# A change to a kernel

A Trainium2 kernel in raw Bass. Each change is traced through the code before it is run; then its result is given, and at the end why.

## The inputs

From the reference program:

~~~python
kernel_name = 'mk_decoder_preln_d2_seqx_r4_e1f229'
~~~

The reference program's inputs, by name, type and shape:

~~~text
x: float32 [8, 512, 256]
ctx_1024: float32 [8, 64, 256]
mask_Bx1xSxS2_bk1: bool [8, 1, 512, 64]
L0_attn_w_q: float32 [256, 1024]
L0_attn_w_k: float32 [256, 1024]
L0_attn_w_v: float32 [256, 1024]
L0_attn_w_proj: float32 [1024, 256]
L0_attn_b_proj: float32 [256]
L0_attn_ln_gamma: float32 [256]
L0_attn_ln_beta: float32 [256]
L0_xattn_Wq: float32 [256, 256]
L0_xattn_bq: float32 [256]
L0_xattn_Wk: float32 [256, 256]
L0_xattn_bk: float32 [256]
L0_xattn_Wv: float32 [256, 256]
L0_xattn_bv: float32 [256]
L0_ffn_W1: float32 [8, 1024, 256]
L0_ffn_b1: float32 [8, 1024]
L0_ffn_W2: float32 [8, 256, 1024]
L0_ffn_b2: float32 [8, 256]
L1_attn_gate_norm_w: float32 [256]
L1_attn_gate_in_norm_w: float32 [256]
L1_attn_gate_w: float32 [8, 256]
L1_attn_gp_norm_w: float32 [8, 256]
L1_attn_gp_w: float32 [8, 1024, 256]
L1_attn_dp_norm_w: float32 [8, 512]
L1_attn_dp_w: float32 [8, 256, 512]
L1_xattn_Wq: float32 [256, 256]
L1_xattn_bq: float32 [256]
L1_xattn_Wk: float32 [256, 256]
L1_xattn_bk: float32 [256]
L1_xattn_Wv: float32 [256, 256]
L1_xattn_bv: float32 [256]
L1_xattn_Wo: float32 [256, 256]
L1_xattn_bo: float32 [256]
L1_ffn_w1: float32 [1024, 256]
L1_ffn_b1: float32 [1024]
L1_ffn_w2: float32 [256, 1024]
L1_ffn_b2: float32 [256]
~~~

## The kernel

This version passes the check below. Parts that the changes do not touch are left out, as marked.

~~~python
from contextlib import ExitStack
import numpy as np
import concourse.bass as bass
from concourse import mybir
F32 = mybir.dt.float32
F16 = mybir.dt.float16
BF16 = mybir.dt.bfloat16
I32 = mybir.dt.int32
U32 = mybir.dt.uint32
U8 = mybir.dt.uint8
ALU = mybir.AluOpType
ACT = mybir.ActivationFunctionType
# ... lines 13 to 16 left out
P = 128
B, S, D = 8, 512, 256
TT = S // P
NT = B * TT
DC = D // P
SK = 64
# ... lines 23 to 27 left out
        self.X = self.sb("X", [P, NT + TT, D], F32)
# ... lines 29 to 31 left out
        self.row_stats, self.mean_var = self.sb("row_stats", [P, NT, 6], F32), self.sb("mean_var", [P, NT, 2], F32)
        self.ps = ctx.enter_context(nc.psum_tensor("ps", [P, 8, 512], F32))
    def sb(self, name, shape, dt, ctx=None):
        return (ctx or self.ctx).enter_context(self.nc.sbuf_tensor(name, shape, dt))
    def sem(self, name, ctx=None):
        return (ctx or self.ctx).enter_context(self.nc.semaphore(name))
def row_statistics(core, n):
    core.nc.vector.bn_stats(core.row_stats[:, n, :], core.X[:, n, :])
# ... lines 40 to 46 left out
    def __init__(self, core, ctx, tag, eps, tiles=TT):
        self.core, self.eps = core, eps
        self.stats = core.sb(f"{tag}_stats", [P, tiles, 6], F32, ctx)
        self.mean_var = core.sb(f"{tag}_mean_var", [P, tiles, 2], F32, ctx)
        self.var = core.sb(f"{tag}_var", [P, tiles], F32, ctx)
        self.half = core.sb(f"{tag}_half", [P, tiles], F32, ctx)
        self.rstd = core.sb(f"{tag}_rstd", [P, tiles], F32, ctx)
        self.tmp = core.sb(f"{tag}_tmp", [P, tiles], F32, ctx)
    def statistics(self, dve, rows):
        nc = self.core.nc
        for t in range(TT):
            nc.vector.bn_stats(self.stats[:, t, :], rows(t))
        dve.drain()
        for t in range(TT):
            nc.vector.bn_aggr(self.mean_var[:, t, :], self.stats[:, t, :])
        dve.drain()
    def inverse_root(self, dve, steps=range(3)):
        nc = self.core.nc
        if 0 in steps:
            nc.vector.tensor_scalar(self.var[:], self.mean_var[:, :, 1], self.eps, None, ALU.add)
            dve.drain()
        rsqrt(nc, dve, self.rstd[:], self.var[:], self.half[:], self.tmp[:], steps)
    def normalise(self, nc, t, out, row):
        return nc.vector.tensor_scalar(out, row, self.mean_var[:, t, 0:1], self.rstd[:, t:t + 1],
                                       ALU.subtract, ALU.mult)
def rsqrt(nc, dve, out, value, half, tmp, steps=range(3)):
# ... lines 73 to 95 left out
        self.core, self.n = core, n
# ... lines 97 to 101 left out
    def turn(self, pe, column):
        nc, ident = self.core.nc, self.core.ident
        pe.wait_ge(self.ready, 1)
        pe.sem_inc(self.ready, -1)
        nc.tensor.transpose(self.columns, column, ident[:]).then_inc(self.turned, 1)
# ... lines 107 to 145 left out
def self_attention(core, x, w_q, w_k, w_v, w_proj, b_proj, gamma, beta):
    nc, X, ps, ident = core.nc, core.X, core.ps, core.ident
    H, HD = 16, 64
    HH = H * HD
    HC = HH // P
    KT = TT
    HALF = S // 2
    QB = S // HD
    ROWS_UP, PROD_DOWN = 2.0 ** 8, 2.0 ** -16
    TOP_DOWN = 2.0 ** -15
    PROBS_UP = 8 * float(np.log(2.0))
    with ExitStack() as ctx:
        sb = lambda name, shape, dt=F32: core.sb(f"a_{name}", shape, dt, ctx)
        sem = lambda name: core.sem(f"a_{name}", ctx)
# ... lines 160 to 162 left out
        bias, gam, bet = (sb(n, [P, D]) for n in ("bias", "gam", "bet"))
# ... lines 164 to 166 left out
        ln = LayerNorm(core, ctx, "a_ln", 1e-5)
# ... lines 168 to 171 left out
        xn = sb("xn", [P, TT, D])
        xnT = sb("xnT", [P, 2, DC, S], F16)
# ... lines 174 to 211 left out
        ROW, ST, AV, JOB = 0, 2, 5, 6
# ... lines 213 to 215 left out
        TURN = {(2 * c + 3) % H: c for c in range(HC)}
        VALUES = {1: (1, 0), 3: (1, 1), 5: (1, 2), 7: (1, 3), 12: (0, 0), 13: (0, 1), 14: (0, 2), 15: (0, 3)}
        TURN_ROWS = 11
        NEXT = 12
# ... lines 220 to 231 left out
        with nc.Block() as block:
# ... lines 233 to 303 left out
                def project(half, t, bank):
                    if t == 0:
                        pe.wait_ge(oT_made, HC // 2)
                        pe.sem_inc(oT_made, -(HC // 2))
                    take(bank)
                    for c in range(half * HC // 2, (half + 1) * HC // 2):
                        last = nc.tensor.matmul(ps[:, JOB + bank, 0:D], oT[:, c, t * P:(t + 1) * P], wp[:, c, :],
                                                start=(c % (HC // 2) == 0), stop=(c % (HC // 2) == HC // 2 - 1))
                    last.then_inc(proj_full, 1)
                def rows(c, pair):
                    s = c % 2
                    if pair == 0:
                        pe.wait_ge(qd_loaded[s], 16 * 2)
                        pe.sem_inc(qd_loaded[s], -(16 * 2))
                    pe.wait_ge(row_taken, 1)
                    pe.sem_inc(row_taken, -1)
                    for j in (2 * pair, 2 * pair + 1):
                        last = nc.tensor.matmul(ps[:, ROW + j % 2, :], qd[:, s, j, :], qk[:, s, K_HI, :], start=True, stop=True)
                    last.then_inc(row_full, 1)
# ... lines 323 to 433 left out
            def _(act):
                def rows_out(c, bank):
                    act.wait_ge(job_act, 1)
                    act.sem_inc(job_act, -1)
                    nc.scalar.activation(xnT[:, 0, c, :], ps[:, JOB + bank, :], ACT.Copy, scale=ROWS_UP).then_inc(job_hi, 1)
                def product_out(q_or_k, c, bank):
                    act.wait_ge(job_act, 1)
                    act.sem_inc(job_act, -1)
                    nc.scalar.activation(qk[:, c % 2, (Q_HI, K_HI)[q_or_k], :], ps[:, JOB + bank, :], ACT.Copy,
                                         scale=PROD_DOWN).then_inc(job_hi, 1)
                def values_out(half, t, bank):
                    act.wait_ge(job_act, 1)
                    act.sem_inc(job_act, -1)
                    nc.scalar.activation(v_hi[:, t, half * 8:(half + 1) * 8, 0:HD],
                                         ps[:, JOB + bank, :].rearrange("p (h d) -> p h d", d=HD), ACT.Copy,
                                         scale=PROD_DOWN).then_inc(job_hi, 1)
# ... lines 450 to 454 left out
                def powers(h, k):
# ... lines 456 to 459 left out
                    nc.scalar.activation(probs[:, h % 2, k, :], scores, ACT.Exp, bias=probs_up[:],
                                         scale=s_scale[:]).then_inc(st_taken, 1)
                    if k % 2:
                        act.drain().then_inc((probs_ready, probs_ready_pool)[k // 2], 1)
                def normalise(b, tiles):
                    if 0 in tiles:
                        act.wait_ge(xn_free, 1)
                        act.sem_inc(xn_free, -1)
                    for t in tiles:
                        n = (b - 1) * TT + t
                        nc.scalar.activation(xn[:, t, :], X[:, b * TT + t, :], ACT.Identity, scale=ln_x.rstd[:, n:n + 1],
                                             bias=x_shift[:, n:n + 1])
                    if TT - 1 in tiles:
                        act.drain().then_inc(xn_rows, 1)
                        act.drain().then_inc(xn_kept, 1)
# ... lines 475 to 509 left out
                for i, w in enumerate((wq, wk, wv)):
                    nc.scalar.activation(w[:, 0].rearrange("p c n -> p (c n)"), w_in[i], ACT.Copy,
                                         scale=up[:, i:i + 1].bitcast(F32)).then_inc(w_hi, 1)
# ... lines 513 to 524 left out
                def normalise(b, tiles):
                    for t in tiles:
                        ln.normalise(nc, t, xn[:, t, :], X[:, b * TT + t, :])
# ... lines 528 to 724 left out
            def _(pool):
                each = lambda vec: vec[:].unsqueeze(1).broadcast_to([P, TT // 2, D])
                halves = (slice(0, TT // 2), slice(TT // 2, TT))
                def base(half):
# ... lines 729 to 733 left out
                    tiles = halves[half]
# ... lines 735 to 767 left out
                def newton(norm, seeded, steps):
# ... lines 769 to 771 left out
                    for _ in steps:
# ... lines 773 to 778 left out
                        nc.gpsimd.tensor_tensor(norm.rstd[:], norm.tmp[:], norm.rstd[:], ALU.mult)
# ... lines 780 to 807 left out
class LookAhead:
    def __init__(self, core, ctx, tag, bank):
        self.core, self.bank = core, bank
        self.ln = LayerNorm(core, ctx, f"{tag}_ln", 1e-5)
        self.xn = core.sb(f"{tag}_xn", [P, TT, D], F32, ctx)
        self.xnT = core.sb(f"{tag}_xnT", [P, DC, S], F32, ctx)
        self.rows_made = core.sem(f"{tag}_rows_made", ctx)
        self.turned = core.sem(f"{tag}_turned", ctx)
        self.turned_out = core.sem(f"{tag}_turned_out", ctx)
    def rows(self, dve, b):
        ln, X = self.ln, self.core.X
        ln.statistics(dve, lambda t: X[:, b * TT + t, :])
        ln.inverse_root(dve)
        self.normalise(dve, b)
    def normalise(self, dve, b):
        for t in range(TT):
            self.ln.normalise(self.core.nc, t, self.xn[:, t, :], self.core.X[:, b * TT + t, :])
        dve.drain().then_inc(self.rows_made, 1)
    def turn(self, pe):
        pe.wait_ge(self.rows_made, 1)
        pe.sem_inc(self.rows_made, -1)
        for c in range(DC):
            if c:
                pe.wait_ge(self.turned_out, 1)
                pe.sem_inc(self.turned_out, -1)
# ... lines 833 to 851 stand in the diff
    def __init__(self, core, ctx):
        self.u = core.sb("gate_u", [P, NT, D], F32, ctx)
        self.logits = core.sb("gate_logits", [P, NT, self.E], F32, ctx)
def middle(core, gate, context, w_q, b_q, w_k, b_k, w_v, b_v, w_1, b_1, w_2, b_2, gate_norm, gate_in_norm, gate_w):
    nc, X, ps, ident, ident16 = core.nc, core.X, core.ps, core.ident, core.ident16
# ... lines 857 to 859 left out
    FC = F // P
    BANKS, EARLY = 8, 6
    E = gate.E
    NORMS, ROWS, SQUARES, QUANTISE, GATES = 1, 2, 3, 4, 5
    GATE_STEPS = GATES
    ps16 = lambda i: ps[:, i, :].bitcast(BF16)
    with ExitStack() as ctx:
        sb = lambda name, shape, dt=F32: core.sb(f"c_{name}", shape, dt, ctx)
        sbf = lambda name, shape, dt=F32: core.sb(f"f_{name}", shape, dt, ctx)
        sem = lambda name: core.sem(f"c_{name}", ctx)
        lasting = lambda name: core.sem(f"c_{name}")
        ln = LayerNorm(core, ctx, "c_ln", 1e-5, NT)
        shift = sb("shift", [P, NT])
        xn, xnT = sb("xn", [P, TT, D]), sb("xnT", [P, DC, S])
# ... lines 874 to 877 left out
        bq_col, bk_col = sb("bq_col", [P, DC]), sb("bk_col", [P, DC])
# ... lines 879 to 886 left out
        f_shift = sbf("shift", [P, TT])
        f_xn, f_xnT = sbf("xn", [P, TT, D]), sbf("xnT", [P, DC, S])
# ... lines 889 to 893 left out
        bias = sbf("bias", [P, 2, DC])
        outT = sbf("outT", [P, DC, S])
        sbg = lambda name, shape, dt=F32: core.sb(f"gate_{name}", shape, dt, ctx)
        mean_var = core.mean_var
        first, first_half, first_tmp, first_root = (sbg(n, [P, 3, TT]) for n in ("first", "first_half", "first_tmp", "first_root"))
# ... lines 899 to 924 left out
        normed, rows_made, rows_turned, rows_out = (sem(n) for n in ("normed", "rows_made", "rows_turned", "rows_out"))
# ... lines 926 to 961 left out
        with nc.Block() as block:
# ... lines 963 to 999 left out
            def _(pe):
# ... lines 1001 to 1007 left out
                def rows(b, c, bank):
                    if c == 0:
                        pe.wait_ge(rows_made, 1)
                        pe.sem_inc(rows_made, -1)
                    take(bank)
                    turn_rows(lambda t: xn[:, t, c * P:(c + 1) * P], bank, rows_turned)
# ... lines 1014 to 1020 left out
                def scores(b, bank):
                    pe.wait_ge(rows_out, DC)
                    pe.sem_inc(rows_out, -DC)
                    take(bank)
                    for t in range(TT):
                        dst = ps[:, bank, t * SK:(t + 1) * SK]
                        for c in range(DC):
                            nc.tensor.matmul(dst, xnT[:, c, t * P:(t + 1) * P], wk_all[:, c, b * SK:(b + 1) * SK],
                                             start=(c == 0), stop=False)
                        last = nc.tensor.matmul(dst, core.ones_row[:], bk_row[0:1, b * SK:(b + 1) * SK], start=False, stop=True)
                    last.then_inc(sc_full, 1)
# ... lines 1032 to 1039 left out
                def values(b, i):
# ... lines 1041 to 1084 left out
                def outputs(b, m):
# ... lines 1086 to 1237 left out
            def _(act):
                def early_out(dst, src, job, column=None):
# ... lines 1240 to 1243 left out
                    else:
                        nc.scalar.activation(dst, src, ACT.Identity, bias=column).then_inc(free[early_bank[job]], 1)
                    act.drain().then_inc(pre_out, 1)
                def normalise(b):
                    for t in range(TT):
                        n = b * TT + t
                        nc.scalar.activation(xn[:, t, :], X[:, n, :], ACT.Identity, scale=ln.rstd[:, n:n + 1], bias=shift[:, n:n + 1])
                    act.drain().then_inc(rows_made, 1)
# ... lines 1252 to 1258 left out
                def rows_turned_out(c, bank):
                    act.wait_ge(rows_turned, 1)
                    act.sem_inc(rows_turned, -1)
                    nc.scalar.activation(xnT[:, c, :], ps[:, bank, :], ACT.Copy).then_inc(free[bank], 1)
# ... lines 1263 to 1290 left out
                def pair_turned(g, m):
# ... lines 1292 to 1295 left out
                    nc.scalar.activation(bias[:, g % 2, m:m + 1], ps[:, bank, D:D + 1], ACT.Identity,
                                         bias=b2_col[:, g * DC + m:g * DC + m + 1]).then_inc(free[bank], 1)
# ... lines 1298 to 1307 left out
                def outputs_out(b, m):
                    bank = bank_of["outT", b, m]
                    act.wait_ge(outT_full, 1)
                    act.sem_inc(outT_full, -1)
                    nc.scalar.activation(outT[:, m, :], ps[:, bank, :], ACT.Identity, bias=bias[:, b % 2, m:m + 1]).then_inc(free[bank], 1)
                    act.drain().then_inc(outT_out, 1)
# ... lines 1314 to 1324 left out
                def quantise(b):
# ... lines 1326 to 1331 left out
                    nc.scalar.activation(g_r[:].rearrange("p t d -> p (t d)"), a.rearrange("p t d -> p (t d)"), ACT.Identity,
                                         bias=minus_up[:])
# ... lines 1334 to 1400 left out
            def _(dve):
                def statistics(b):
                    for n in range(b * TT, (b + 1) * TT):
                        nc.vector.bn_stats(ln.stats[:, n, :], X[:, n, :])
                def less_maximum(bank):
                    dve.wait_ge(sc_full, 1)
                    dve.sem_inc(sc_full, -1)
                    rows = ps[:, bank, 0:TT * SK].rearrange("p (t k) -> p t k", k=SK)
# ... lines 1409 to 1584 left out
                for b in range(B + GATE_STEPS):
                    if b + 1 < B:
                        less_maximum(bank_of["scores", b + 1])
# ... lines 1588 to 1602 left out
def quantise_rows(nc, dve, rows, peak, step, per_step, scale_tile):
    nc.vector.tensor_reduce(peak, rows, AX.X, ALU.max, apply_absolute_value=True)
# ... lines 1605 to 1616 left out
class Routes:
    def __init__(self, core, ctx):
        self.core = core
        self.K = 2
        self.ROWS = NT * P
        self.outbox = core.nc.dram_tensor("expert_out", (self.ROWS + 1, D), F32, kind="Internal").ap()
        self.slot = core.sb("m_slot", [P, self.K, NT + 2 * TT], U32, ctx)
        self.share = core.sb("m_share", [P, self.K, NT + 2 * TT], F32, ctx)
    def prepare(self, ctx):
        self.got = self.core.sb("b_got", [P, self.K, TT, D], F32, ctx)
        self.slot_now = self.core.sb("b_slot_now", [P, self.K, TT], U32, ctx)
        self.fetched = [[self.core.sem(f"b_fetched{i}{t}") for t in range(TT)] for i in range(self.K)]
        self.used = self.core.sem("b_used", ctx)
    def choose(self, pool, b, first=False):
        if not first:
            pool.wait_ge(self.used, self.K * TT)
# ... lines 1633 to 1647 stand in the diff
                self.core.nc.vector.scalar_tensor_tensor(
                    out=row, in0=self.got[:, i, t, :], scalar=self.share[:, i, bass.ds(b * TT + t, 1)], in1=row,
                    op0=ALU.mult, op1=ALU.add).then_inc(self.used, 1)
            dve.drain()
    def leave(self, dve):
        for t in range(TT):
            for i in range(self.K):
                dve.wait_ge(self.fetched[i][t], 16 * (B + 2))
def experts(core, routes, gate, up_norm, up_w, down_norm, down_w):
    nc, X, ps, ident, ident16 = core.nc, core.X, core.ps, core.ident, core.ident16
    E, I, K = 8, 512, 2
    ROOM = min(int(I * 1.5), NT * P // E)
    ROWS = E * ROOM
    assert K == routes.K and ROWS == routes.ROWS
    slot, share, outbox = routes.slot, routes.share, routes.outbox
    RT = ROOM // P
# ... lines 1664 to 1668 left out
    with ExitStack() as outer:
# ... lines 1670 to 1672 left out
        with ExitStack() as ctx:
# ... lines 1674 to 1688 left out
            kept_r = [sb(f"kept{i}", [P, NT, E]) for i in range(K)]
# ... lines 1690 to 1693 left out
            before = sb("before", [P, NT, E])
# ... lines 1695 to 1704 left out
            with nc.Block() as block:
# ... lines 1706 to 1723 left out
                def _(pool):
# ... lines 1725 to 1739 left out
                    pool.wait_ge(sent, 16 * K * NT)
                @block.scalar
                def _(act):
# ... lines 1743 to 1753 left out
                    def turned_out(e):
# ... lines 1755 to 1768 left out
                def _(pe):
# ... lines 1770 to 1778 left out
                    def turn():
# ... lines 1780 to 1901 left out
        with ExitStack() as ctx:
# ... lines 1903 to 1908 left out
            value, half, tmp, rstd, peak, per_step = (sb(n, [P, RT]) for n in ("value", "half", "tmp", "rstd", "peak", "per_step"))
# ... lines 1910 to 1924 left out
            with nc.Block() as block:
# ... lines 1926 to 1956 left out
                def _(act):
                    def whole(out, rows, ready, done):
                        act.wait_ge(ready, 1)
                        act.sem_inc(ready, -1)
                        nc.scalar.activation(out.rearrange("p t n -> p (t n)"), rows.rearrange("p t n -> p (t n)"), ACT.Identity,
                                             bias=minus_round[:]).then_inc(done, 1)
# ... lines 1963 to 1967 left out
                    def gate(j, t):
                        act.wait_ge(g_full, 1)
                        act.sem_inc(g_full, -1)
                        nc.scalar.activation(gated[:, t % 2, :], ps[:, G + 2 * (t % 2), :], ACT.Silu,
                                             scale=step[:, j, t:t + 1]).then_inc(gated_made, 1)
# ... lines 1973 to 1983 left out
                    def results(j):
                        act.wait_ge(c_stored, 16)
                        act.sem_inc(c_stored, -16)
                        for i in range(2):
                            act.wait_ge(c_full, 1)
                            act.sem_inc(c_full, -1)
                            for t in (2 * i, 2 * i + 1):
                                nc.scalar.activation(c_out[:, t, :], ps[:, R2T + i, (t % 2) * D:(t % 2 + 1) * D], ACT.Copy,
                                                     scale=h_step[:, j, t:t + 1]).then_inc(c_made, 1)
# ... lines 1993 to 2089 left out
                def _(dve):
                    def mean_of(e, i):
                        return w_mean[:, bass.ds(e, 1), i]
                    def rows(e, j):
                        dve.wait_ge(x_loaded[j], 16)
                        dve.sem_inc(x_loaded[j], -16)
                        for t in range(RT):
                            nc.vector.tensor_tensor(a[:, t, :], x_in[:, j, t, :], up_n[:, e, :], ALU.mult)
                        dve.drain().then_inc(x_used, 1)
                        quantise_rows(nc, dve, a[:], peak[:], step[:, j], per_step[:],
                                      lambda t: (a[:, t, :], per_step[:, t:t + 1]))
                        nc.vector.tensor_scalar(step[:, j], step[:, j], mean_of(e, 0), None, ALU.mult)
                        dve.drain().then_inc(a_round, 1)
# ... lines 2103 to 2109 left out
                    def hidden_rows(e, j):
# ... lines 2111 to 2115 left out
                        for t in range(RT):
                            nc.vector.scalar_tensor_tensor(out=h[:, j, t, :], in0=h[:, j, t, :], scalar=rstd[:, t:t + 1],
# ... lines 2118 to 2123 left out
                    def expert(e, j, last):
                        hidden(j, 0)
                        hidden(j, 1)
                        if not last:
                            rows(e + 1, (j + 1) % 2)
# ... lines 2129 to 2133 left out
                    rows(0, 0)
                    dve.wait_ge(down_loaded, 16)
                    with dve.Fori(0, E // 2 - 1) as pair:
# ... lines 2137 to 2140 left out
def masked_attention(core, routes, next_weights, context, mask, w_q, b_q, w_k, b_k, w_v, b_v, w_o, b_o):
    nc, X, ps, ident = core.nc, core.X, core.ps, core.ident
    H = 16
    HD = D // H
# ... lines 2145 to 2148 left out
    with ExitStack() as ctx:
        sb = lambda name, shape, dt=F32: core.sb(f"x_{name}", shape, dt, ctx)
        sem = lambda name: core.sem(f"x_{name}", ctx)
        lasting = lambda name: core.sem(f"x_{name}")
        ahead = LookAhead(core, ctx, "x", 7)
        routes.prepare(ctx)
        w = sb("w", [P, 4, DC, D])
        c_rows, cT = sb("c_rows", [P, CT, D]), sb("cT", [P, DC, KEYS])
        bq_col, bk_col = sb("bq_col", [P, DC]), sb("bk_col", [P, DC])
# ... lines 2158 to 2165 left out
        qT = sb("qT", [P, DC, S])
# ... lines 2167 to 2169 left out
        o, oT = sb("o", [P, D]), sb("oT", [P, DC, P])
        kv_loaded, loaded, made = lasting("kv_loaded"), lasting("loaded"), sem("made")
# ... lines 2172 to 2182 stand in the diff
            def _(sp):
                def load_w(i, done):
# ... lines 2185 to 2194 left out
                load_column(bq_col, b_q, loaded)
# ... lines 2196 to 2202 left out
            def _(pool):
# ... lines 2204 to 2211 left out
                                            pattern=[[width, n]], channel_multiplier=-1)
                    pool.drain()
# ... lines 2214 to 2226 stand in the diff
                    nc.gpsimd.tensor_tensor(s[:, t % 2], s[:, t % 2], top[:, t % 2].unsqueeze(2).broadcast_to([P, H, SK]),
                                            ALU.subtract).then_inc(less_top, 1)
                pool.wait_ge(loaded, 16 * LOADS)
                add_bias(0)
# ... lines 2231 to 2248 stand in the diff
                for c in range(DC):
                    for t in range(CT):
# ... lines 2251 to 2265 left out
                        last.then_inc(v_full, 1)
                pe.wait_ge(pre_out, DC)
# ... lines 2268 to 2274 stand in the diff
                    for c in range(DC):
                        last = nc.tensor.matmul(ps[:, SC + c, :], qT[:, c, t * P:(t + 1) * P],
                                                k_blocks[:, c, :, bass.ds(b * SK, SK)], start=True, stop=True)
                    last.then_inc(sc_full, 1)
# ... lines 2279 to 2285 left out
                def values(b):
                    pe.wait_ge(pT_out, 1)
                    pe.sem_inc(pT_out, -1)
                    for c in range(PC):
                        last = nc.tensor.matmul(ps[:, AV, c * (2 * HD + 2):(c + 1) * (2 * HD + 2)], pT[:, c, :],
                                                v_blocks[:, b, c, :], start=True, stop=True)
                    last.then_inc(av_full, 1)
                def turn_outputs():
                    pe.wait_ge(o_made, 1)
                    pe.sem_inc(o_made, -1)
                    for c in range(DC):
                        last = nc.tensor.transpose(ps[:, OT, c * P:(c + 1) * P], o[:, c * P:(c + 1) * P], ident[:])
                    last.then_inc(oT_full, 1)
# ... lines 2299 to 2361 stand in the diff
                pe.sem_inc(v_out, -(B // 2))
                scores(0, 0)
# ... lines 2364 to 2373 stand in the diff
            def _(act):
                act.wait_ge(kv_loaded, 16 * KV_LOADS)
# ... lines 2376 to 2379 left out
                for m in range(DC):
                    act.wait_ge(pre_full, 1)
                    act.sem_inc(pre_full, -1)
                    nc.scalar.activation(kT[:, m, :], ps[:, m, :], ACT.Identity, bias=bk_col[:, m:m + 1]).then_inc(pre_out, 1)
# ... lines 2384 to 2390 stand in the diff
                    flat = s[:, t % 2].rearrange("p h k -> p (h k)")
                    nc.scalar.activation(flat, flat, ACT.Exp).then_inc(powers, 1)
                def outputs_out():
# ... lines 2394 to 2416 stand in the diff
                for c in range(DC):
                    for h in range(HPC):
                        last = nc.scalar.activation(k_blocks[:, c, h, :], kT[:, c, :], ACT.Copy, scale=own_head[:, h:h + 1])
                last.then_inc(blocks_made, 1)
                ahead.turn_out(act)
# ... lines 2422 to 2432 stand in the diff
                routes.add(dve, 0)
                ahead.rows(dve, 0)
                dve.drain().then_inc(rows_kept, 1)
# ... lines 2436 to 2445 left out
                for j in range(2):
                    for b in range(B):
                        nc.vector.tensor_scalar(v_blocks[:, b, :, j * HD:(j + 1) * HD], halves[:, b, :, j, :], own_half[:, j:j + 1],
                                                None, ALU.mult)
                    nc.vector.tensor_scalar(v_blocks[:, :, :, 2 * HD + j], v_blocks[:, :, :, 2 * HD + j], own_half[:, j:j + 1],
# ... lines 2451 to 2461 stand in the diff
                    nc.vector.scalar_tensor_tensor(
                        out=s[:, t % 2], in0=ps[:, SC:SC + 2, :].rearrange("p b (h k) -> p (b h) k", k=SK),
                        scalar=HD ** -0.5, in1=low[:, bass.ds(b * TT + t, 1), :].broadcast_to([P, H, SK]),
                        op0=ALU.mult, op1=ALU.add).then_inc(sc_taken, 1)
                    dve.drain()
                    nc.vector.tensor_reduce(top[:, t % 2], s[:, t % 2], AX.X, ALU.max).then_inc(top_made, 1)
                def outputs():
                    dve.wait_ge(av_full, 1)
                    dve.sem_inc(av_full, -1)
                    heads = ps[:, AV, 0:PC * (2 * HD + 2)].rearrange("p (c n) -> p c n", c=PC)
                    nc.vector.reciprocal(inv[:], heads[:, :, 2 * HD:])
                    dve.drain()
                    nc.vector.tensor_tensor(o[:].rearrange("p (c j d) -> p c j d", j=2, d=HD),
                                            heads[:, :, 0:2 * HD].rearrange("p c (j d) -> p c j d", d=HD),
                                            inv[:].unsqueeze(3).broadcast_to([P, PC, 2, HD]), ALU.mult).then_inc(o_made, 1)
                def add_x(b, t):
# ... lines 2478 to 2514 stand in the diff
    FC = F // P
# ... lines 2516 to 2528 left out
def quantised_pair(core, weights, result):
    nc, X, ps, ident, ident16 = core.nc, core.X, core.ps, core.ident, core.ident16
    F, FC = weights.F, weights.FC
# ... lines 2532 to 2535 left out
    with ExitStack() as ctx:
        sb = lambda name, shape, dt=F32: core.sb(f"q_{name}", shape, dt, ctx)
        sem = lambda name: core.sem(f"q_{name}", ctx)
        mean_var = core.mean_var
        value, half, newton, rstd, row_shift = (sb(n, [P, NT]) for n in ("value", "half", "newton", "rstd", "row_shift"))
        xn = sb("xn", [P, 2, TT, D])
# ... lines 2542 to 2552 left out
        hb, scale, shift = sb("hb", [P, FC]), sb("scale", [P, FC]), sb("shift", [P, FC])
# ... lines 2554 to 2556 left out
        normed, rows_dve, rows_act, rows_used = sem("normed"), sem("rows_dve"), sem("rows_act"), sem("rows_used")
# ... lines 2558 to 2561 left out
        turned, turned_out = sem("turned"), sem("turned_out")
# ... lines 2563 to 2569 left out
        ROWS, TURN, OUT, BACK = 4, 2, 4, 6
        BACK_AT = 2
        with nc.Block() as block:
            @block.sync
            def _(sp):
                rows = result.rearrange("b s d -> (b s) d").rearrange("(t p) d -> p t d", p=P)
                for b in range(B):
                    sp.wait_ge(rows_done, 1)
                    sp.sem_inc(rows_done, -1)
                    sp.dma_start(rows[:, b * TT:(b + 1) * TT, :], X[:, b * TT:(b + 1) * TT, :]).then_inc(stored, 16)
                sp.wait_ge(stored, 16 * B)
            @block.tensor
            def _(pe):
                def turn_rows(b):
# ... lines 2584 to 2588 left out
                    for c in range(DC):
                        pe.wait_ge(turned_out, 1)
                        pe.sem_inc(turned_out, -1)
# ... lines 2592 to 2619 left out
                def outputs(b, n):
# ... lines 2621 to 2646 left out
                pe.sem_inc(turned_out, 2 * DC)
# ... lines 2648 to 2669 left out
                pe.wait_ge(turned_out, 2 * DC)
                pe.sem_inc(turned_out, -(2 * DC))
# ... lines 2672 to 2701 left out
            def _(act):
                def whole(w, per, w8, n, done):
# ... lines 2704 to 2706 left out
                    nc.scalar.activation(w8[:].rearrange("p c n -> p (c n)"), w[:].rearrange("p c n -> p (c n)"), ACT.Identity,
                                         bias=minus_up[:])
                    act.drain().then_inc(done, 1)
                def last_tile(b):
                    t = TT - 1
                    n = b * TT + t
                    if b >= 2:
                        act.wait_ge(rows_used, 1)
                        act.sem_inc(rows_used, -1)
# ... lines 2716 to 2718 left out
                def rows_out(b):
                    for c in range(DC):
                        act.wait_ge(turned, 1)
                        act.sem_inc(turned, -1)
                        nc.scalar.activation(xT[:, c, b * S:(b + 1) * S], ps[:, ROWS + 2 * (b % 2) + c, :], ACT.Copy).then_inc(turned_out, 1)
# ... lines 2724 to 2762 left out
                def hidden_out(c):
                    act.wait_ge(h_full, 1)
                    act.sem_inc(h_full, -1)
                    nc.scalar.activation(z[:, c % 4, :], ps[:, c % 4, :], ACT.Relu, scale=scale[:, c:c + 1],
                                         bias=shift[:, c:c + 1]).then_inc(z_made, 1)
                def outputs_out():
                    act.wait_ge(out_full, 1)
                    act.sem_inc(out_full, -1)
                    nc.scalar.activation(outT[:, 0, :], ps[:, OUT, :], ACT.Identity, scale=unit2[:, 0:1], bias=b2_col[:, 0:1]).then_inc(out_taken, 1)
                    act.drain().then_inc(outT_act, 1)
# ... lines 2773 to 2782 left out
            def _(dve):
# ... lines 2784 to 2816 left out
                for b in range(B):
                    rows_peak(b)
                    if b + 2 < B:
                        dve.drain().then_inc(rows_used, 1)
# ... lines 2821 to 2880 left out
                def outputs_out():
                    dve.wait_ge(out_full_dve, 1)
                    dve.sem_inc(out_full_dve, -1)
                    nc.vector.tensor_scalar(outT[:, 1, :], ps[:, OUT + 1, :], unit2[:, 1:2], b2_col[:, 1:2], ALU.mult, ALU.add).then_inc(out_taken, 1)
                    dve.drain().then_inc(outT_dve, 1)
                def add_x(b):
                    for i in range(2):
                        dve.wait_ge(back_full, 1)
                        dve.sem_inc(back_full, -1)
                        seq = X[:, b * TT + 2 * i:b * TT + 2 * i + 2, :]
                        nc.vector.tensor_tensor(seq, ps[:, BACK + i, :].rearrange("p (j d) -> p j d", d=D), seq,
                                                ALU.add).then_inc(back_taken, 1)
                    dve.drain().then_inc(rows_done, 1)
# ... lines 2894 to 2905 left out
        core = Core(nc, ctx)
# ... lines 2907 to 2909 left out
        routes = Routes(core, ctx)
# ... lines 2911 to 2935 left out
~~~

## The check

Each version is built for the chip and then run in the instruction-level simulator with its race detector on. The run must end, and the outputs must be finite and agree with the reference within bounds. A version can fail by a data race, a semaphore race, a deadlock, NaN or inf, wrong values, a read of memory that it has not written, or a refusal by the build. The simulator fills memory that was never written with NaN and refuses most reads of bytes that still belong to an earlier tile.

## Change 1, to the kernel above

~~~diff
--- before.py
+++ after.py
@@ -833,19 +833,19 @@
             self.turn_chunk(c)
         pe.wait_ge(self.turned_out, 1)
         pe.sem_inc(self.turned_out, -1)
-    def turn_chunk(self, c):
-        nc, ps = self.core.nc, self.core.ps
+    def turn_chunk(self, c, bank=None):
+        nc, ps, bank = self.core.nc, self.core.ps, self.bank if bank is None else bank
         for t in range(TT):
-            last = nc.tensor.transpose(ps[:, self.bank, t * P:(t + 1) * P],
+            last = nc.tensor.transpose(ps[:, bank, t * P:(t + 1) * P],
                                        self.xn[:, t, c * P:(c + 1) * P], self.core.ident[:])
         last.then_inc(self.turned, 1)
     def turn_out(self, act):
         for c in range(DC):
             self.chunk_out(act, c)
-    def chunk_out(self, act, c):
+    def chunk_out(self, act, c, bank=None):
         act.wait_ge(self.turned, 1)
         act.sem_inc(self.turned, -1)
-        self.core.nc.scalar.activation(self.xnT[:, c, :], self.core.ps[:, self.bank, :],
+        self.core.nc.scalar.activation(self.xnT[:, c, :], self.core.ps[:, self.bank if bank is None else bank, :],
                                        ACT.Copy).then_inc(self.turned_out, 1)
 class GateRows:
     E = 8
@@ -1633,15 +1633,15 @@
             pool.sem_inc(self.used, -(self.K * TT))
         self.core.nc.gpsimd.tensor_copy(self.slot_now[:], self.slot[:, :, bass.ds(b * TT, TT)])
         pool.drain()
-    def fetch(self, pool, tiles):
-        for t in tiles:
-            for i in range(self.K):
+    def fetch(self, pool, choices):
+        for i in choices:
+            for t in range(TT):
                 self.core.nc.gpsimd.indirect_dma_start(
                     out=self.got[:, i, t, :], out_offset=None, in_=self.outbox,
                     in_offset=bass.IndirectOffsetOnAxis(ap=self.slot_now[:, i, t:t + 1], axis=0),
                     bounds_check=self.ROWS, oob_is_err=False).then_inc(self.fetched[i][t], 16)
-    def add(self, dve, b):
-        for i in range(self.K):
+    def add(self, dve, b, choices=range(2)):
+        for i in choices:
             for t in range(TT):
                 row = self.core.X[:, b * TT + t, :]
                 dve.wait_ge(self.fetched[i][t], b * 16 + 16)
@@ -2172,11 +2172,14 @@
         pre_full, pre_out, blocks_made = sem("pre_full"), sem("pre_out"), sem("blocks_made")
         v_full, v_out = sem("v_full"), sem("v_out")
         q_full, q_out = sem("q_full"), sem("q_out")
-        rows_kept, rows_used, bias_added = sem("rows_kept"), sem("rows_used"), sem("bias_added")
+        rows_kept, bias_added = sem("rows_kept"), sem("bias_added")
+        shift = sb("shift", [P, TT])
+        root_made, root_used = sem("root_made"), sem("root_used")
         sc_full, sc_taken, top_made, less_top, powers = (sem(n) for n in ("sc_full", "sc_taken", "top_made", "less_top", "powers"))
         pT_full, pT_out, av_full, o_made = (sem(n) for n in ("pT_full", "pT_out", "av_full", "o_made"))
         oT_full, oT_out, out_full, out_done = (sem(n) for n in ("oT_full", "oT_out", "out_full", "out_done"))
         SC, PT, AV, OT, OUT, MISC = 0, 2, 4, 5, 6, 7
+        CHUNK = (MISC, OUT)
         KV_LOADS, LOADS = 1 + 2 + DC + 1, 2 + DC + 2
         with nc.Block() as block:
             @block.sync
@@ -2214,13 +2217,12 @@
                 pool.drain().then_inc(made, 2)
                 for b in range(2):
                     routes.choose(pool, b, first=(b == 0))
-                    routes.fetch(pool, range(TT))
+                    routes.fetch(pool, range(2))
                 def add_bias(b):
                     pool.wait_ge(rows_kept, 1)
                     pool.sem_inc(rows_kept, -1)
                     seq = X[:, bass.ds(b * TT, TT), :]
                     nc.gpsimd.tensor_tensor(seq, seq, bo_row[:].unsqueeze(1).broadcast_to([P, TT, D]), ALU.add).then_inc(bias_added, 1)
-                FETCHES = ((), (0,), (1,), (2, 3))
                 def less_maximum(t):
                     pool.wait_ge(top_made, 1)
                     pool.sem_inc(top_made, -1)
@@ -2231,18 +2233,19 @@
                 less_maximum(0)
                 less_maximum(1)
                 routes.choose(pool, 2)
-                routes.fetch(pool, range(TT))
+                routes.fetch(pool, range(2))
                 with pool.Fori(0, B - 1) as b:
                     for t in range(TT):
                         less_maximum(t)
                         if t == 1:
                             add_bias(b + 1)
+                        if t == 2:
                             routes.choose(pool, b + 3)
-                        routes.fetch(pool, FETCHES[t])
+                            routes.fetch(pool, (0,))
+                        if t == 3:
+                            routes.fetch(pool, (1,))
                 less_maximum(2)
                 less_maximum(3)
-                pool.wait_ge(rows_kept, 1)
-                pool.sem_inc(rows_kept, -1)
             @block.tensor
             def _(pe):
                 pe.wait_ge(kv_loaded, 16 * KV_LOADS)
@@ -2268,7 +2271,7 @@
                 pe.sem_inc(pre_out, -DC)
                 def queries(m):
                     for c in range(DC):
-                        last = nc.tensor.matmul(ps[:, MISC, :], w[:, 0, c, m * P:(m + 1) * P], ahead.xnT[:, c, :],
+                        last = nc.tensor.matmul(ps[:, CHUNK[m], :], w[:, 0, c, m * P:(m + 1) * P], ahead.xnT[:, c, :],
                                                 start=(c == 0), stop=(c == DC - 1))
                     last.then_inc(q_full, 1)
                 def scores(b, t):
@@ -2299,63 +2302,49 @@
                 def project():
                     pe.wait_ge(oT_out, 1)
                     pe.sem_inc(oT_out, -1)
+                    pe.wait_ge(out_done, 1)
+                    pe.sem_inc(out_done, -1)
                     for c in range(DC):
                         last = nc.tensor.matmul(ps[:, OUT, 0:D], oT[:, c, :], w[:, 3, c, :], start=(c == 0), stop=(c == DC - 1))
                     last.then_inc(out_full, 1)
-                def sequence(b, more):
+                def sequence(b, more, first=False):
                     for t in range(TT):
+                        behind = t > 0 or not first
                         turn_weights(t)
-                        if t:
+                        if behind:
                             turn_outputs()
-                        if t + 2 < TT:
+                        if t + 2 < TT or more:
                             pe.wait_ge(sc_taken, 1)
                             pe.sem_inc(sc_taken, -1)
-                            scores(b, t + 2)
-                        elif more:
-                            if t == 2:
-                                pe.wait_ge(q_out, 1)
-                                pe.sem_inc(q_out, -1)
-                            pe.wait_ge(sc_taken, 1)
-                            pe.sem_inc(sc_taken, -1)
-                            scores(b + 1, t - 2)
-                        if t == 1 and more:
-                            queries(0)
-                        if t:
-                            if t >= 2:
-                                pe.wait_ge(out_done, 1)
-                                pe.sem_inc(out_done, -1)
+                            scores(b, t + 2) if t + 2 < TT else scores(b + 1, t - 2)
+                        if t == 1:
+                            if more:
+                                pe.wait_ge(ahead.turned_out, DC)
+                                pe.sem_inc(ahead.turned_out, -DC)
+                                queries(0)
+                                queries(1)
+                            values(b)
+                            if more:
+                                pe.wait_ge(q_out, DC)
+                                pe.sem_inc(q_out, -DC)
+                            project()
+                            continue
+                        if behind:
                             project()
                         values(b)
-                        if t == 3 and more:
+                        if t == 0 and more:
                             pe.wait_ge(ahead.rows_made, 1)
                             pe.sem_inc(ahead.rows_made, -1)
-                            ahead.turn_chunk(0)
-                        if t == 1 and more:
-                            pe.wait_ge(q_out, 1)
-                            pe.sem_inc(q_out, -1)
-                            queries(1)
-                    if more:
-                        pe.wait_ge(ahead.turned_out, 1)
-                        pe.sem_inc(ahead.turned_out, -1)
-                        ahead.turn_chunk(1)
-                    turn_outputs()
-                    pe.wait_ge(out_done, 1)
-                    pe.sem_inc(out_done, -1)
-                    project()
-                    if more:
-                        pe.wait_ge(ahead.turned_out, 1)
-                        pe.sem_inc(ahead.turned_out, -1)
-                    pe.wait_ge(out_done, 1)
-                    pe.sem_inc(out_done, -1)
+                            ahead.turn_chunk(0, CHUNK[0])
+                            pe.wait_ge(out_done, 1)
+                            ahead.turn_chunk(1, CHUNK[1])
+                pe.sem_inc(out_done, 1)
                 ahead.turn(pe)
-                pe.sem_inc(rows_used, 1)
                 pe.wait_ge(loaded, 16 * LOADS)
                 queries(0)
-                pe.wait_ge(q_out, 1)
-                pe.sem_inc(q_out, -1)
                 queries(1)
-                pe.wait_ge(q_out, 1)
-                pe.sem_inc(q_out, -1)
+                pe.wait_ge(q_out, DC)
+                pe.sem_inc(q_out, -DC)
                 pe.wait_ge(blocks_made, 1)
                 pe.sem_inc(blocks_made, -1)
                 pe.wait_ge(v_out, B // 2)
@@ -2364,10 +2353,14 @@
                 pe.wait_ge(sc_taken, 1)
                 pe.sem_inc(sc_taken, -1)
                 scores(0, 1)
-                ahead.turn(pe)
-                with pe.Fori(0, B - 1) as b:
-                    sequence(b, more=True)
+                sequence(0, more=True, first=True)
+                with pe.Fori(0, B - 2) as b:
+                    sequence(b + 1, more=True)
                 sequence(B - 1, more=False)
+                turn_outputs()
+                project()
+                pe.wait_ge(out_done, 1)
+                pe.sem_inc(out_done, -1)
                 pe.wait_ge(sc_taken, 1)
                 pe.sem_inc(sc_taken, -1)
             @block.scalar
@@ -2384,7 +2377,7 @@
                 def queries_out(m):
                     act.wait_ge(q_full, 1)
                     act.sem_inc(q_full, -1)
-                    nc.scalar.activation(qT[:, m, :], ps[:, MISC, :], ACT.Identity, bias=bq_col[:, m:m + 1]).then_inc(q_out, 1)
+                    nc.scalar.activation(qT[:, m, :], ps[:, CHUNK[m], :], ACT.Identity, bias=bq_col[:, m:m + 1]).then_inc(q_out, 1)
                 def power(t):
                     act.wait_ge(less_top, 1)
                     act.sem_inc(less_top, -1)
@@ -2394,23 +2387,32 @@
                     act.wait_ge(oT_full, 1)
                     act.sem_inc(oT_full, -1)
                     nc.scalar.activation(oT[:].rearrange("p c q -> p (c q)"), ps[:, OT, 0:D], ACT.Copy).then_inc(oT_out, 1)
-                def sequence(more):
+                def normalise(b):
+                    act.wait_ge(root_made, 1)
+                    act.sem_inc(root_made, -1)
+                    for t in range(TT):
+                        nc.scalar.activation(ahead.xn[:, t, :], X[:, b * TT + t, :], ACT.Identity,
+                                             scale=ahead.ln.rstd[:, t:t + 1], bias=shift[:, t:t + 1])
+                    act.drain().then_inc(ahead.rows_made, 1)
+                    act.sem_inc(rows_kept, 1)
+                    act.sem_inc(root_used, 1)
+                def sequence(b, more, first=False):
                     for t in range(TT):
                         act.wait_ge(pT_full, 1)
                         act.sem_inc(pT_full, -1)
                         nc.scalar.activation(pT[:].rearrange("p c q -> p (c q)"),
                                              ps[:, PT:PT + 2, :].rearrange("p b n -> p (b n)"), ACT.Copy).then_inc(pT_out, 1)
-                        if t:
+                        if t or not first:
                             outputs_out()
                         if t + 1 < TT or more:
                             power((t + 1) % TT)
+                        if t == 0 and more:
+                            normalise(b + 1)
+                            ahead.chunk_out(act, 0, CHUNK[0])
+                            ahead.chunk_out(act, 1, CHUNK[1])
                         if t == 1 and more:
                             queries_out(0)
                             queries_out(1)
-                        if t == 3 and more:
-                            ahead.chunk_out(act, 0)
-                            ahead.chunk_out(act, 1)
-                    outputs_out()
                 act.wait_ge(made, 1)
                 act.sem_inc(made, -1)
                 act.drain()
@@ -2422,11 +2424,14 @@
                 act.wait_ge(loaded, 16 * LOADS)
                 for m in range(DC):
                     queries_out(m)
-                ahead.turn_out(act)
                 power(0)
-                with act.Fori(0, B - 1) as b:
-                    sequence(more=True)
-                sequence(more=False)
+                sequence(0, more=True, first=True)
+                with act.Fori(0, B - 2) as b:
+                    sequence(b + 1, more=True)
+                sequence(B - 1, more=False)
+                outputs_out()
+                act.wait_ge(root_made, 1)
+                act.sem_inc(root_made, -1)
             @block.vector
             def _(dve):
                 nc.vector.memset(v_blocks[:], 1.0)
@@ -2451,11 +2456,12 @@
                                             None, ALU.mult)
                 dve.wait_ge(loaded, 16 * LOADS)
                 nc.vector.tensor_scalar(low[:], mask8[:], -1e15, None, ALU.mult)
-                dve.wait_ge(rows_used, 1)
-                dve.sem_inc(rows_used, -1)
-                routes.add(dve, 1)
-                ahead.rows(dve, 1)
-                dve.drain().then_inc(rows_kept, 1)
+                def root(steps):
+                    ahead.ln.inverse_root(dve, steps)
+                    if 2 in steps:
+                        nc.vector.scalar_tensor_tensor(out=shift[:], in0=ahead.ln.mean_var[:, :, 0], scalar=-1.0, in1=ahead.ln.rstd[:],
+                                                       op0=ALU.mult, op1=ALU.mult)
+                        dve.drain().then_inc(root_made, 1)
                 def maximum(b, t):
                     dve.wait_ge(sc_full, 1)
                     dve.sem_inc(sc_full, -1)
@@ -2478,37 +2484,46 @@
                     dve.wait_ge(out_full, 1)
                     dve.sem_inc(out_full, -1)
                     nc.vector.tensor_tensor(X[:, b * TT + t, :], ps[:, OUT, 0:D], X[:, b * TT + t, :], ALU.add).then_inc(out_done, 1)
-                def sequence(b, more):
+                def sequence(b, more, first=False):
                     for t in range(TT):
-                        if t == 1:
-                            dve.wait_ge(bias_added, 1)
-                            dve.sem_inc(bias_added, -1)
                         if t + 2 < TT:
                             maximum(b, t + 2)
                         elif more:
                             maximum(b + 1, t - 2)
-                        if t:
-                            add_x(b, t - 1)
-                        outputs()
-                        if t:
+                        if t == 1:
+                            outputs()
+                            dve.wait_ge(bias_added, 1)
+                            dve.sem_inc(bias_added, -1)
+                            add_x(b, 0)
+                        else:
+                            if t or not first:
+                                add_x(b, t - 1)
+                            outputs()
+                        if t or not first:
                             row_statistics(core, b * TT + t - 1)
-                        if more and t == 0:
-                            routes.add(dve, b + 2)
-                        if more and t == 1:
-                            ahead.ln.statistics(dve, lambda i: X[:, (b + 2) * TT + i, :])
-                            ahead.ln.inverse_root(dve)
-                        if more and t == 2:
-                            ahead.normalise(dve, b + 2)
-                            dve.drain().then_inc(rows_kept, 1)
-                    add_x(b, TT - 1)
-                    dve.drain()
-                    row_statistics(core, b * TT + TT - 1)
+                        if more:
+                            if t < 2:
+                                routes.add(dve, b + 2, (t,))
+                            if t == 2:
+                                dve.wait_ge(root_used, 1)
+                                dve.sem_inc(root_used, -1)
+                                ahead.ln.statistics(dve, lambda i: X[:, (b + 2) * TT + i, :])
+                                root((0,))
+                            if t == 3:
+                                root((1, 2))
                 maximum(0, 0)
                 maximum(0, 1)
-                with dve.Fori(0, B - 1) as b:
-                    sequence(b, more=True)
+                routes.add(dve, 1)
+                ahead.ln.statistics(dve, lambda i: X[:, TT + i, :])
+                root(range(3))
+                sequence(0, more=True, first=True)
+                with dve.Fori(0, B - 2) as b:
+                    sequence(b + 1, more=True)
                     dve.drain()
                 sequence(B - 1, more=False)
+                add_x(B - 1, TT - 1)
+                dve.drain()
+                row_statistics(core, NT - 1)
                 routes.leave(dve)
 class PairWeights:
     F = 1024
~~~

### Trace

1. Hunks in order.
   - `turn_chunk` and `chunk_out` take an optional PSUM bank.
   - `fetch` goes by choice i instead of by tile, and `add` can take some of the choices.
   - `rows_used` is dropped. `shift` [P, TT], `root_made`, `root_used` and `CHUNK = (7, 6)` are added.
   - Pool: `choose(b + 3)` moves to t==2 and the fetches to t==2 and t==3. The closing `rows_kept` wait goes.
   - PE: `queries(m)` uses bank `CHUNK[m]`. `project` waits on `out_done` itself. Chunk turns move to t==0. Tile 3 of a sequence is finished in the next one.
   - ACT: `normalise(b)` is new, and its increments feed `rows_made`, `rows_kept` and `root_used`.
   - DVE: `root` is new, `add` is split over t=0 and t=1, and at t==1 `outputs()` precedes `add_x`.

2. Does `out_done` balance? PE adds 1 at the start. In sequence 0 at t=0 there is no project; `pe.wait_ge(out_done, 1)` sees that 1 and leaves it. At t=1 `project` takes it to 0 and `add_x(0, 0)` returns it to 1. In sequence 1 at t=0, `project` writes tile 3 of sequence 0, `add_x` gives 1, the bare wait passes, and bank 6 is free for chunk 1. After the last project a wait and decrement leave 0. It balances.

3. Is bank 6 shared safely in the loop? Chunk 1 is turned there after the bare wait. ACT reads it in `chunk_out(act, 1, CHUNK[1])`. PE waits `ahead.turned_out, DC` before `queries(1)` overwrites it, and waits `q_out, DC` before `project()` does. Bank 7 follows the same two waits. In the prologue, `queries(1)` writes bank 6 before `pe.wait_ge(v_out, B // 2)`. The banks of the value products stand in lines left out, so this stays open and carries no verdict.

4. Semaphore totals.
   - `root_made`: DVE gives 1 before sequence 0 and 7 in sequences 0 to 6, so 8. ACT takes 7 in `normalise` and 1 at the end.
   - `root_used`: 7 given, 7 taken at t==2.
   - `rows_kept`: 1 from DVE and 7 from ACT; Pool takes `add_bias(0)` and 7 more.
   - `sc_taken`: 32 maxima; PE takes 1 + 28 + 2 + 1 = 32.
   - `used`: nine adds (0 to 8) of 8; choices 1 to 9 take nine times 8. Ten fetches leave each `fetched` at 160, which is 16 * (B + 2).

   No wait starves on count.

5. Can the new order deadlock? In sequence b, ACT at t=0 needs `root_made`, given at t=3 of sequence b-1 or before sequence 0. DVE at t=2 needs `root_used`, given by ACT at t=0. Pool's `choose(b + 3)` follows the third `less_maximum`, whose `top_made` comes from DVE at t=2, after both adds. At PE t=1, `values(b)` comes before `project()`, matching DVE's `outputs()` before `add_x(b, 0)`. ACT reaches `queries_out` after `outputs_out`, whose `oT_full` PE gave earlier. No cycle appears.

6. Are `xn`, `xnT` and `qT` reused too early? ACT rewrites `xn` only after it waited `turned` for both previous chunks. It rewrites `xnT` after both `q_full`. It rewrites `qT` at t=1 after `q_full`, and the queries follow `scores(b, 3)` on PE; the Trainium skill's page "TensorE: Matmul & The Clock Gate" says matmuls complete in program order, so those reads are over.

7. Are `shift`, `rstd` and X rows ordered? `shift` is written by `scalar_tensor_tensor`, then `dve.drain().then_inc(root_made, 1)` precedes ACT's read. The next statistics and root wait for `root_used`, which ACT raises behind its drain. X[b+1] is read by ACT before Pool's `add_bias(b + 1)`, through `rows_kept`. Splitting `add` keeps a `dve.drain()` after each choice, so the second addition to a row follows the first.

8. `o`: at t=1, `outputs()` rewrites `o` while PE may be turning tile 0. It first waits `av_full` from `values(b)`, issued behind `turn_outputs()` on PE, so the in-order completion closes it.

9. DVE neighbours around the moved `add_x`. Before the change, for t ≥ 1 the order was `add_x(b, t - 1)`, `outputs()`, `row_statistics(core, b * TT + t - 1)`. `outputs()` holds `dve.drain()` between its reciprocal and its product, so the write of X was drained before `bn_stats` read it. The new branches for t = 0, 2 and 3 keep that order: `add_x`, then `outputs()` with its drain, then the statistics.

   The new t==1 branch is `outputs()`, the wait on `bias_added`, its decrement, then `add_x(b, 0)`. The very next DVE instruction is `row_statistics(core, b * TT + 0)`. By hand for b=0: `tensor_tensor` writes X[:, 0, :] and increments `out_done`, then `bn_stats(core.row_stats[:, 0, :], core.X[:, 0, :])` reads X[:, 0, :].

10. Is there anything between those two? `add_x` ends in `.then_inc(out_done, 1)`, and DVE never waits on `out_done`; only PE does. `row_statistics` is one line, with no drain inside. The `bias_added` wait and the drain in `outputs()` both precede the write. The Trainium skill's page "VectorE: DVE Perf Modes" warns that the automatic pipeline flush does not make a same-engine read-after-write safe, and measured stale tails without a semaphore or an intervening op. So the read of 256 fp32 per partition is unordered with the write. It recurs in each sequence, at rows 0, 4, 8 and so on to 28.

11. Remaining places. The end of the DVE block has `add_x(B - 1, TT - 1)`, `dve.drain()`, `row_statistics(core, NT - 1)`, which is ordered. At t=3, `root((1, 2))` runs on statistics drained at t=2. `bias_added` may stand at 2 when DVE waits for 1, but both increments come from Pool in order, so the earlier one meets it. `shift` adds 16 bytes per partition.

12. Weighing: counts, banks in the loop and cross-engine handovers hold on the printed lines. The prologue use of bank 6 is undecided because its lines are left out. The certain fault is the undrained read of X[:, b*TT, :] by `bn_stats` straight after `add_x(b, 0)` at t==1, present on every schedule and met in sequence 0. The forecast is that the race detector reports a data race on X between two DVE instructions.

Verdict before the run: it fails with a data race (chance of passing: 6 in 100).

### Result

The version failed with a data race.

~~~text
RaceCondition: Single-core race (core 0)
READ(x_low) without proper synchronization with prior op WRITE(x_low) which is DVE instruction #2593, but this READ is only synchronized with DVE instructions through #2574.
Prior Instruction I-28708 : DVE TensorScalarPtr wait:S[x_loaded]>=96 out=[dt.float32@x_low_set:[[2048, 128], [1, 2048]]] in=[dt.uint8@x_mask8_set:[[2048, 128], [1, 2048]], -1000000000000000] op0=AluOpType.mult reverse0=False op1=AluOpType.bypass reverse1=False apply_transpose=False is_tensor_scalar_addr=False is_scalar_tensor_tensor=False is_tensor_tensor_scan=False negate_second_output=False 
Current Instruction I-28711 : DVE TensorScalarPtr out=[dt.float32@x_s_set:[[2048, 128], [1, 1024]]] in=[dt.float32@ps_set:[[4096, 128], [1, 1024]], 0.25, dt.float32@x_low_set:[[2048, 128], [0, 16], [1, 64]]] op0=AluOpType.mult reverse0=False op1=AluOpType.add reverse1=False apply_transpose=False is_tensor_scalar_addr=False is_scalar_tensor_tensor=True is_tensor_tensor_scan=False negate_second_output=False  update:S[x_sc_taken]++1
~~~

## Trying a fix

The prior WRITE, #2593 (I-28708), is `low[:] = mask8[:] * -1e15`. The READ, I-28711, is the `scalar_tensor_tensor` of `maximum(0, 0)`, with `low` as in1; it is synchronized with DVE only through #2574. Before the change, `routes.add(dve, 1)`, `ahead.rows(dve, 1)` and their drains stood between the two. The change moved them behind both prologue maxima. The `sc_full` wait covers PE's scores, and `maximum` drains only after its read. A repair needs a DVE drain between the write and the first maximum; directly behind the write it serves every later reader. The same slip stands at t == 1, as step 9 found: `add_x(b, 0)` writes X and `row_statistics` reads that row at once. A drain behind `add_x(b, 0)` mends it.

~~~diff
--- before.py
+++ after.py
@@ -2457,4 +2457,5 @@
                 dve.wait_ge(loaded, 16 * LOADS)
                 nc.vector.tensor_scalar(low[:], mask8[:], -1e15, None, ALU.mult)
+                dve.drain()
                 def root(steps):
                     ahead.ln.inverse_root(dve, steps)
@@ -2496,4 +2497,5 @@
                             dve.sem_inc(bias_added, -1)
                             add_x(b, 0)
+                            dve.drain()
                         else:
                             if t or not first:
~~~

Both same-engine reads now stand behind a drain that follows their write. The drains change no semaphore count, bank or allocation, and wait only for earlier DVE work, so they add no cycle. What remains is a fault hidden by the early stop: the prologue's use of bank 6 and the partial steps of `rsqrt` rest on left-out lines, and ACT's `sem_inc` calls rely on the drain before them. The other handovers recount cleanly, so passing is likely. Chance of passing: 84 in 100.

The patched version passed the check.

The run passed, so it confirms that the two drains together leave nothing for the check to report; the patched version was not run on a chip. The patch cures the reported pair. The X drain follows from the code, but no run tested it alone. The try says that a repair needs a drain; a DVE wait on a semaphore that the write itself raises would also order the pair. A second correction: `ahead.rows(dve, 1)` was not moved whole; `ahead.ln.statistics` and `root(range(3))` replace it, and ACT's `normalise` writes the rows.

## Why change 1 failed

The rule comes from the message: a read on the same engine must be synchronised with the earlier write. The Trainium skill's page "VectorE: DVE Perf Modes" agrees that the automatic flush does not make a same-engine read-after-write safe. Before the change, the drains inside the prologue's add and row normalisation, and the `dve.drain()` that closed it, protected the read of `low`. The same rule decides the X rows at t==1, where the drain between the reciprocal and the product of `outputs()` stood behind `add_x` before the change.

On a chip. The skill page measured stale tails for such reads. Here the two instructions follow each other with only semaphore operations between, and the reader starts at the tile's beginning, so actual harm on a chip is not settled.

The trace in hindsight. Right outcome, but by another pair than the reported one. Steps 9 and 10 found `add_x(b, 0)` followed by `bn_stats` with no drain; the patched version orders that pair, but its own race was not run. The reported pair on `low` was missed: no step examined which drains left with the removed prologue block, and step 11's "Remaining places" skipped that spot. Step 12's forecast of a report on X is false: `maximum(0, 0)` runs before sequence 0, where the X pair is first met. The bank 6 doubt of step 3 rested on left-out lines; the patched version keeps that use and passes in the simulator.

To carry over. For read-after-write pairs: when drains, or the instructions around them, are removed or moved on the Vector or Scalar engine, list every write before that place and every read after it on that engine, and check that a drain or own-engine wait still separates each pair that touches the same bytes.
